# A change to a kernel

A Trainium2 kernel in raw Bass. Each change is traced through the code before it is run; then its result is given, and at the end why.

## The inputs

The reference program's inputs, by name, type and shape:

~~~text
x: float32 [6250, 128]
src: int32 [100000]
dst: int32 [100000]
edge_attr_16: float32 [100000, 16]
L0_gnn_Wq: float32 [128, 128]
L0_gnn_Wk: float32 [128, 128]
L0_gnn_Wv: float32 [128, 128]
L0_gnn_W0: float32 [128, 128]
L0_gnn_ln1_g: float32 [128]
L0_gnn_ln1_b: float32 [128]
L0_gnn_fc1_w: float32 [128, 512]
L0_gnn_fc1_b: float32 [512]
L0_gnn_fc2_w: float32 [512, 128]
L0_gnn_fc2_b: float32 [128]
L0_gnn_ln2_g: float32 [128]
L0_gnn_ln2_b: float32 [128]
L1_gnn_req_emb: float32 [1, 16]
L1_gnn_W1f: float32 [160, 128]
L1_gnn_b1f: float32 [128]
L1_gnn_W2f: float32 [128, 128]
L1_gnn_b2f: float32 [128]
L1_gnn_W1b: float32 [160, 128]
L1_gnn_b1b: float32 [128]
L1_gnn_W2b: float32 [128, 128]
L1_gnn_b2b: float32 [128]
L1_gnn_Wu: float32 [128, 128]
L1_gnn_bu: float32 [128]
L1_gnn_eps: float32 [1]
~~~

## The kernel

This version passes the check below. Parts that the changes do not touch are left out, as marked.

~~~python
from contextlib import ExitStack
import concourse.bass as bass
from concourse import mybir
F32 = mybir.dt.float32
BF16 = mybir.dt.bfloat16
I32 = mybir.dt.int32
ALU = mybir.AluOpType
ACT = mybir.ActivationFunctionType
AX_X = mybir.AxisListType.X
ds = bass.ds
P = 128
N = 6250
D = 128
E = 100000
H = 8
DH = D // H
FF = 512
FC = FF // P
EA = 16
HALF = E // 2
EPS = 1e-5
BIG = 1e30
AW = DH + 1
RW = H * AW
QKV = 3 * D
W = P
G = 14
CH = G * P
NW = N + W
PIECES = ((0, 4), (4, 3), (7, 4), (11, 3))
NP_ = len(PIECES)
PVA = 7
HW = H * G
RING = 4
TE = 112
NB0 = -(-E // CH)
ALL0 = (NB0 + 1) * CH
DB = CH + 2
DC = G + 2
LEAD = 2 * RING
ITERS0 = -(-(NB0 + N // W - LEAD) // RING)
assert RING * ITERS0 + LEAD + 4 <= TE <= P
BLK = -(-HALF // CH)
NB = 2 * BLK
# ... lines 45 to 47 left out
SKIP = NB * CH - (BASE1 + HALF)
HEAD1 = HALF - (CH - SKIP)
END1 = NB * CH
TF = 6
# ... lines 52 to 54 left out
EG = 7
KE = EG * EA
KR = KE - EA
EN = EG * D
NE = G // EG
MAGIC = 1.5 * 2 ** 23
FAR = 1e5
BASE = 8
LATE = 3 + 2 * (EG - 1)
EP, EQ = 80, 625
PT, PG = 49, 7
PGROUPS = PT // PG
PN = P * PT
FULL = N // PT
LAST = N - FULL * PT
assert PT == PG * PGROUPS and FULL == P - 1
WHOLE = 112
TAB = PN + W
def gnn_kernel(nc, x, src, dst, ea, wq, wk, wv, w0, ln1g, ln1b, fc1w, fc1b, fc2w, fc2b, ln2g, ln2b,
               req, w1f, b1f, w2f, b2f, w1b, b1b, w2b, b2b, wu, bu, eps, out):
    with ExitStack() as ctx:
        def dram(name, shape, dt):
            return nc.dram_tensor(name, shape, dt, kind="Internal").ap()
        def sb(name, shape, dt=F32):
            return ctx.enter_context(nc.sbuf_tensor(name, shape, dt))
        def sem(name):
            return ctx.enter_context(nc.semaphore(name))
# ... lines 82 to 91 left out
        xs = sb("xs", [P, PT * D])
        nodes = sb("nodes", [P, NW])
        identw = sb("identw", [P, 2 * P])
        ident = identw[:, 0:P]
        iota_row = sb("iota_row", [P, P])
        iota_col = sb("iota_col", [P, 1])
        ones = sb("ones", [P, P])
        w0_sb = sb("w0_sb", [P, D])
        fc1_sb = sb("fc1_sb", [P, FF])
        fc2_sb = sb("fc2_sb", [P, FC, D])
# ... lines 102 to 104 left out
        g2_rows = sb("g2_rows", [P, D])
        b2_row = sb("b2_row", [1, D])
# ... lines 107 to 122 left out
        ARENA = 32864
        arena = sb("arena", [P, ARENA])
        top = [0]
        def carve(n, start=None):
            if start is not None:
                top[0] = start
            a = arena[:, top[0]:top[0] + n]
            top[0] += n
            assert top[0] <= ARENA, top[0]
            return a
# ... lines 133 to 168 left out
        KVR = 3
# ... lines 170 to 176 left out
        FW = 2304
# ... lines 178 to 204 left out
        def node_buf(n):
            a = xs[:, used[0]:used[0] + n]
            used[0] += n
            assert used[0] <= PT * D
            return a
        xw = node_buf(RING * D)
# ... lines 211 to 214 left out
        h1Tr = node_buf(W)
        ffT = node_buf(FC * W)
        tq = node_buf(D)
        s3 = node_buf(D)
        x1 = node_buf(D)
        x1T = node_buf(W)
        sh = node_buf(RING * W)
# ... lines 222 to 224 left out
        mv = [node_buf(2) for _ in range(3)]
        neg = [node_buf(1) for _ in range(3)]
        lnv = [node_buf(1) for _ in range(3)]
        rstd = [node_buf(1) for _ in range(3)]
# ... lines 229 to 232 left out
        ps = ctx.enter_context(nc.psum_tensor("ps", [P, 8 * 512], F32))
        def bank(b, n=1):
            return ps[:, b * 512:(b + n) * 512]
# ... lines 236 to 242 left out
        s_pre = sem("s_pre"); s_d0 = sem("s_d0"); s_arr = sem("s_arr"); s_ea = sem("s_ea");
        s_mark = sem("s_mark"); s_markf = sem("s_markf"); s_markb = sem("s_markb")
        s_tab = sem("s_tab"); s_turn = sem("s_turn"); s_tab0 = sem("s_tab0")
        s_tabo = sem("s_tabo"); s_tabi = sem("s_tabi")
        s_dv = sem("s_dv"); s_wq = sem("s_wq"); s_init = sem("s_init")
        l_ix = [sem(f"l_ix{k}") for k in range(RING)]
        l_ld = [sem(f"l_ld{k}") for k in range(RING)]
        l_db = sem("l_db")
        l_qw = [sem(f"l_qw{k}") for k in range(2)]
        l_g = [[sem(f"l_g{u}_{k}") for k in range(NP_)] for u in range(RING)]
        l_hot = sem("l_hot"); l_sq = sem("l_sq"); l_hT = sem("l_hT"); l_q = sem("l_q"); l_prod = sem("l_prod")
        l_dif = sem("l_dif"); l_penl = sem("l_penl"); l_dcr = sem("l_dcr"); l_paqc = sem("l_paqc")
        l_ml = sem("l_ml"); l_lr = sem("l_lr"); l_xy = sem("l_xy"); l_cd = sem("l_cd"); l_d = sem("l_d"); l_e = sem("l_e")
        l_pva = sem("l_pva"); l_pvb = sem("l_pvb"); l_agg = sem("l_agg"); l_cur = sem("l_cur"); l_av = sem("l_av")
        l_ra = sem("l_ra"); l_avT = sem("l_avT"); l_over = sem("l_over")
        l_xw = [sem(f"l_xw{k}") for k in range(RING)]
        l_dd = sem("l_dd"); s_move = sem("s_move"); n_xn = sem("n_xn"); n_tq = sem("n_tq"); n_emb = sem("n_emb"); n_res = sem("n_res"); n_v1 = sem("n_v1"); n_n1 = sem("n_n1")
        n_hTp = sem("n_hTp"); n_hT = sem("n_hT"); n_xT = sem("n_xT"); n_fcp = sem("n_fcp"); n_f1s = sem("n_f1s")
        n_v2 = sem("n_v2"); n_s2 = sem("n_s2"); n_s3 = sem("n_s3"); n_v3 = sem("n_v3"); n_x1 = sem("n_x1")
        n_yp = sem("n_yp"); n_ys = sem("n_ys"); n_yo = sem("n_yo"); n_yfree = sem("n_yfree")
        n_b1 = sem("n_b1"); n_b1s = sem("n_b1s"); n_fc1 = sem("n_fc1"); n_al = sem("n_al")
        m_zero = sem("m_zero"); m_y = sem("m_y")
        m_ld = [sem(f"m_ld{k}") for k in range(RING)]
        m_at = [sem(f"m_at{k}") for k in range(RING)]
        m_ix = [sem(f"m_ix{k}") for k in range(RING)]
# ... lines 268 to 276 left out
        v3 = lambda a, b: a.rearrange("p (b c) -> p b c", b=b)
# ... lines 278 to 281 left out
        def bases(eng, *pairs):
            for s_, lag in pairs:
                eng.sem_inc(s_, BASE - lag)
        def counter(eng, name, start):
            c = eng.alloc_register(name)
            eng.reg_mov(c, start)
            return c
        def passes4(eng, one_pass, n, depth=3):
            for c in range(RING):
                one_pass(c, *(c - k if c >= k else None for k in range(depth + 1)))
            with eng.Fori(0, n) as i:
                for c in range(RING):
                    one_pass(c, *(i * RING + (c + RING - k) for k in range(depth + 1)))
            for c in range(depth):
                one_pass(c, *(n * RING + (c + RING - k) if k > c else None for k in range(depth + 1)))
        def passes8(eng, one_pass, n):
            for c in range(LEAD):
                one_pass(c % RING, *(c - k if c >= k else None for k in range(9)))
            with eng.Fori(0, n) as i:
                for c in range(RING):
                    one_pass(c, *(i * RING + (c + LEAD - k) for k in range(9)))
            for c in range(8):
                one_pass(c % RING, *(n * RING + (c + LEAD - k) if k > c else None for k in range(9)))
        def linker(eng, s_):
            made = eng.alloc_register("made")
            eng.reg_mov(made, 0)
            def link(ins, apart=False):
                ins.then_inc(s_, 1)
                eng.reg_add(made, made, 1)
                if apart:
                    eng.wait_ge(s_, 1)
                eng.wait_ge(s_, made)
            return link
        @block.sync
        def _(sp):
# ... lines 317 to 330 left out
            def store_rows(i):
                u = slots[i][0]
                sp.wait_ge(s_ca, acts(i * PG + PG - 1))
                sp.wait_ge(s_cv, vecs(i * PG + PG - 1))
                sp.dma_start(by_row(kvq_tab, i * PG, PG), kvst_s[:, u, :, :]).then_inc(s_kvo[u], 16)
            entry0 = lambda chunk, f, top_: sp.value_load(tab_sb[0][0:1, ds(chunk + f * TE, 1)], min_val=0, max_val=top_)
            by_lane = lambda a: a.rearrange("(p g) -> p g", g=G)
            def load_index(chunk, r):
                off = entry0(chunk, 0, NB * CH)
                sp.dma_start(v3(idx, RING)[:, r, :], by_lane(i0[ds(off, CH)])).then_inc(l_ix[r], 16)
            def load_heads(chunk, r):
                off = entry0(chunk, 0, NB * CH)
                sp.dma_start(v3(dcol, RING)[:, r, 0:G], by_lane(d0[ds(off, CH)])).then_inc(l_ld[r], 16)
                sp.dma_start(v3(dcol, RING)[:, r, G:DC], by_lane(d0[ds(off + G, CH)])[:, 0:2]).then_inc(l_ld[r], 16)
            def load_line(chunk):
                off = entry0(chunk, 0, NB * CH)
                sp.dma_start(dstb, d0[ds(off, DB)].rearrange("(a n) -> a n", a=1).to_broadcast([P, DB])).then_inc(l_db, 16)
            def load_queries(chunk, u):
                base = entry0(chunk, 1, N)
                sp.dma_start(v3(qwin, 2)[:, u, :], kvq_tab[ds(base, W), 2 * D:QKV]).then_inc(l_qw[u], 16)
            def first_loads():
                sp.wait_ge(s_tab0, 2)
                sp.wait_ge(s_arr, 16 * 3)
                sp.wait_ge(s_d0, 48)
                for c in range(RING):
                    off = sp.value_load(tab_sb[0][0:1, ds(c, 1)], min_val=0, max_val=NB * CH)
                    sp.dma_start(v3(idx, RING)[:, c, :], by_lane(i0[ds(off, CH)])).then_inc(l_ix[c], 16)
                    if c == 0:
                        sp.dma_start(dstb, d0[ds(off, DB)].rearrange("(a n) -> a n", a=1).to_broadcast([P, DB])).then_inc(l_db, 16)
                    if c < 2:
                        sp.dma_start(v3(dcol, RING)[:, c, 0:G], by_lane(d0[ds(off, CH)])).then_inc(l_ld[c], 16)
                        sp.dma_start(v3(dcol, RING)[:, c, G:DC], by_lane(d0[ds(off + G, CH)])[:, 0:2]).then_inc(l_ld[c], 16)
# ... lines 363 to 385 left out
            def load_features(chunk, r):
                base = entry0(chunk, 2, N - W)
                sp.dma_start(v3(xw, RING)[:, r, :], x[ds(base, W), :]).then_inc(l_xw[r], 16)
                lower = entry0(chunk, 3, W)
                sp.dma_start(v3(sh, RING)[:, r, :], moves[ds(lower, P), :]).then_inc(l_xw[r], 16)
            def store_y(chunk, u):
                base = entry0(chunk, 1, N)
                sp.wait_ge(s_init, 3)
                sp.wait_ge(n_ys, turned8)
                sp.wait_ge(s_init, 3)
                sp.wait_ge(n_yo, written)
                sp.sem_inc(n_yfree, 1)
                sp.dma_start(y_tab.rearrange("(n w) d -> n (w d)", w=2)[ds(base, W), :], v3(yst, 2)[:, u, :]).then_inc(n_yo, 16)
                sp.reg_add(written, written, 16)
            def load_chunk(chunk, r):
                off = sp.value_load(tab_sb[1][0:1, ds(TF * chunk, 1)], min_val=0, max_val=NB * CH)
                rows_at = sp.value_load(tab_sb[1][0:1, ds(TF * chunk + 5, 1)], min_val=0, max_val=E - CH)
                sp.dma_start(v3(eat, RING)[:, r, :], ea[ds(rows_at, CH), :].rearrange("(p g) f -> p (g f)", g=G)).then_inc(m_at[r], 16)
                sp.dma_start(v3(idx1, RING)[:, r, :], i1[ds(off, CH)].rearrange("(p g) -> p g", g=G)).then_inc(m_ix[r], 16)
                sp.dma_start(v3(dcol1, RING)[:, r, :], d1[ds(off, CH)].rearrange("(p g) -> p g", g=G)).then_inc(m_ld[r], 16)
            def sp_edges(r, new, a_, b_, c_, e_, f_, g_, h_, k_):
                u = r % 2
                if new is not None:
# ... lines 409 to 416 left out
                    sp.wait_ge(l_hT, formed)
                    load_line(new + 3)
                    sp.wait_ge(s_arr, 16 * 3)
                    sp.wait_ge(l_ml, ended)
                    load_index(new + 4, r)
                if new is None and a_ is not None:
                    sp.wait_ge(s_tabi, 48)
                    for c in range(RING):
                        load_chunk(c, c)
                if b_ is not None:
                    sp.wait_ge(s_tab0, 3)
                    sp.wait_ge(s_move, 32)
                    if g_ is not None:
                        sp.wait_ge(l_cd, seen)
                    load_features(b_, (r + 2) % RING)
                if k_ is not None:
                    store_y(k_, u)
                for c in (ended, picked, formed, seen, turned8):
                    sp.reg_add(c, c, 1)
                sp.reg_add(asked, asked, NP_)
                if type(new) is int and new < RING:
                    late_loads(new)
                if new is not None and r == RING - 1:
                    sp.reg_add(all_i, all_i, 16)
                    sp.reg_add(all_l, all_l, 64)
# ... lines 442 to 444 left out
            def late_loads(c):
                if c == 0:
# ... lines 447 to 451 left out
                    sp.dma_start(fc1_sb[:, :], fc1w).then_inc(s_wn, 16)
                    sp.dma_start(fc2_sb[:, :, :], fc2w.rearrange("(c p) d -> p c d", p=P)).then_inc(s_wn, 16)
                if c == 1:
                    sp.wait_ge(s_tabo, 48)
                    sp.dma_start(tab_sb[1][:, :], tab1.rearrange("(a e) f -> a (e f)", a=1)).then_inc(s_tabi, 16)
                    sp.dma_start(nj[1][:, :], neg1.rearrange("(a e) -> a e", a=1).to_broadcast([P, TE])).then_inc(s_tabi, 16)
                    sp.dma_start(way_sb[:, :], ways.rearrange("(a e) f -> a (e f)", a=1).to_broadcast([P, 2 * TE])).then_inc(s_tabi, 16)
                    sp.dma_start(g2_rows[:, :], row(ln2g).to_broadcast([P, D])).then_inc(s_wn, 16)
                    sp.dma_start(b2_row[:, :], row(ln2b)).then_inc(s_wn, 16)
                    sp.dma_start(fc1b_sb[:, :], fc1b.rearrange("(c p) -> p c", p=P), allow_slow_non_contiguous=True).then_inc(s_wn, 16)
                    for k, t in enumerate((ln1g, ln1b, fc2b)):
                        sp.dma_start(ln1_cols[:, k:k + 1], t.rearrange("(p a) -> p a", a=1)).then_inc(s_wn, 16)
# ... lines 464 to 482 left out
            for r in range(RING):
                sp.wait_ge(s_init, 3)
                sp.wait_ge(l_ix[r], all_i)
                sp.wait_ge(l_ld[r], all_d if r < 2 else all_f)
            sp.wait_ge(s_init, 3)
            sp.wait_ge(l_db, all_l)
            sp.wait_ge(l_qw[0], all_e)
            sp.wait_ge(l_qw[1], all_e)
            sp.sem_inc(l_over, 1)
            sp.wait_ge(s_init, 3)
            sp.wait_ge(n_yo, written)
            sp.sem_inc(m_y, 1)
# ... lines 495 to 500 left out
            sp.sem_inc(f_dma, 32)
            def sp_msgs(r, new, a_, b_, c_):
                u = r % 2
                if new is not None:
# ... lines 505 to 526 left out
        def _(pool):
            g = nc.gpsimd
            g.memset(identw[:, :], 0.0).then_inc(s_const, 1)
            g.memset(ones[:, :], 1.0).then_inc(s_const, 1)
            pool.wait_ge(s_const, 2)
            g.affine_select(out=identw[:, :], in_=identw[:, :], compare_op=ALU.not_equal, fill=1.0, base=0,
                            pattern=[[-1, 2 * P]], channel_multiplier=1).then_inc(s_const, 1)
            g.iota(iota_row[:, :], [[1, P]], base=0, channel_multiplier=0, allow_small_or_imprecise_dtypes=True).then_inc(s_const, 1)
            g.iota(iota_col[:, :], [[0, 1]], base=0, channel_multiplier=1, allow_small_or_imprecise_dtypes=True).then_inc(s_const, 1)
            g.iota(iota_r, [[RING, 64]], base=0, channel_multiplier=0, allow_small_or_imprecise_dtypes=True).then_inc(s_const, 1)
            g.memset(fill, 0.0).then_inc(s_pool, 1)
            pool.wait_ge(s_pool, 1)
# ... lines 539 to 547 left out
            pool.dma_start(d0[1:1 + E].rearrange("(h p c) -> p h c", h=2, c=EQ), v3(dstf, 2)[0:EP]).then_inc(s_d0, 16)
            def by_edge(to, fills, halves):
                for a0, a1 in ((HALF, BASE1), (LAST1, LAST1 + SKIP), (END1, ALL1)):
                    pool.dma_start(one(to[a0:a1]), fills(a1 - a0)).then_inc(s_ea, 16)
                pool.dma_start(to[0:HALF].rearrange("(p c) -> p c", c=EQ), halves[0:EP, 0, :]).then_inc(s_ea, 16)
                full, part = divmod(HEAD1, EQ)
                pool.dma_start(to[BASE1:BASE1 + full * EQ].rearrange("(p c) -> p c", c=EQ), halves[0:full, 1, :]).then_inc(s_ea, 16)
                pool.dma_start(one(to[BASE1 + full * EQ:BASE1 + HEAD1]), halves[full:full + 1, 1, 0:part]).then_inc(s_ea, 16)
                rest = LAST1 + SKIP + EQ - part
                pool.dma_start(one(to[LAST1 + SKIP:rest]), halves[full:full + 1, 1, part:EQ]).then_inc(s_ea, 16)
                pool.dma_start(to[rest:END1].rearrange("(p c) -> p c", c=EQ), halves[full + 1:EP, 1, :]).then_inc(s_ea, 16)
# ... lines 559 to 632 left out
            def gather_edges(r):
                pool.wait_ge(l_over, 4)
                pool.wait_ge(m_ix[r], landed)
                pool.wait_ge(m_agg, slot_free)
                for k, (s0, n) in enumerate(PIECES):
                    for t in range(s0, s0 + n):
                        g.indirect_dma_start(yg_s[:, r, t, :], None, y_tab,
                                             bass.IndirectOffsetOnAxis(ap=v3(idx1, RING)[:, r, t:t + 1], axis=0)).then_inc(m_g[r][k], 16)
                pool.reg_add(slot_free, slot_free, 1)
            def gather_ring():
                for r in range(RING):
                    gather_edges(r)
                pool.reg_add(landed, landed, 16)
# ... lines 646 to 653 left out
            def load_marks(at, start, n):
                starts = dst[start:start + n * CH].rearrange("(b c) -> c b", c=CH)[0:1, :]
                act.dma_start(marki[:, at:at + n], starts, allow_slow_non_contiguous=True).then_inc(s_mark, 16)
            def load_mark(at, start):
                act.dma_start(marki[:, at:at + 1], one(dst[start:start + 1])).then_inc(s_mark, 16)
# ... lines 659 to 667 left out
            def act_first(i):
                act.wait_ge(s_xTp, i + 1)
                a.activation(v3(xT, 2)[:, i % 2, :], bank(0, 2)[:, 0:PG * P], ACT.Copy).then_inc(s_xT, 1)
# ... lines 671 to 727 left out
            def asked_from(chunk):
                return not (type(chunk) is int and chunk < 2)
            def penalties(u, r):
                act.wait_ge(l_dif, plus1)
                steps = v3(dif0, 2)[:, u, :]
                a.activation(v3(pen, RING)[:, r, :], steps, ACT.Copy, scale=-BIG)
                a.activation(v3(penl, RING)[:, r, 0:HW].rearrange("p (h g) -> p h g", h=H)[:, :, 1:G],
                             steps[:, None, 1:G].to_broadcast([P, H, G - 1]), ACT.Copy, scale=-BIG).then_inc(l_penl, 1)
                act.reg_add(plus1, plus1, 1)
            def unit(at):
                link(a.activation(lnv[at], mv[at][:, 1:2], ACT.Ln, bias=eps_ln[:, :]))
                return a.activation(rstd[at], lnv[at], ACT.Exp, scale=-0.5)
            def normalised(to, rows_, at):
                link(unit(at))
                link(a.activation(shift[at], neg[at], ACT.Identity, scale=rstd[at]))
                return a.activation(to, rows_, ACT.Identity, scale=rstd[at], bias=shift[at])
# ... lines 744 to 839 left out
            def act_rows(chunk, r, before):
                u = r % 2
                act.wait_ge(m_ld[r], landed_)
                act.wait_ge(m_hot, before)
                a.activation(dcr1, v3(dcol1, RING)[:, r, :], ACT.Identity, bias=nj[1][:, ds(chunk, 1)]).then_inc(m_dcr, 1)
                a.activation(v3(sel, 2)[:, u, :], way_sb[:, ds(chunk * 2, 2)], ACT.Copy).then_inc(m_sel, 1)
            def act_attr(u, made_):
                act.wait_ge(m_eTp, made_)
                a.activation(v3(eaT, 2)[0:KE, u, :], bank(4)[0:KE, 0:NE * P], ACT.Copy).then_inc(m_eT, 1)
            def act_relu(u, k):
                s0, n = PIECES[k]
                act.wait_ge(m_hid, mixed_)
                a.activation(yg_s[:, u, s0:s0 + n, :], yg_s[:, u, s0:s0 + n, :], ACT.Relu).then_inc(m_con, 1)
                act.reg_add(mixed_, mixed_, 1)
# ... lines 854 to 882 left out
        def _(pe):
# ... lines 884 to 889 left out
            def pe_first(i):
                pe.wait_ge(s_x[(i + 1) // 2], 16)
                if i == 0:
                    pe.wait_ge(s_xb[0], 32)
                if i == 1:
                    pe.wait_ge(s_xb[1], 16)
                if i:
                    pe.wait_ge(s_xT, i)
                for t in range(PG):
                    j = i * PG + t
                    last = tp(bank(0, 2)[:, t * P:(t + 1) * P], xs[:, j * D:(j + 1) * D], ident[:, :])
                last.then_inc(s_xTp, 1)
            def turn_table():
                pe.wait_ge(s_tab, 1)
                for f in range(2):
                    tp(bank(7)[0:1, (f + 1) * TE:(f + 2) * TE], tbe[0:TE, f:f + 1], ident[0:TE, 0:TE])
                mm(bank(7)[:, 3 * TE:4 * TE], ones[0:TE, :], diag[0:TE, :]).then_inc(s_turn, 1)
# ... lines 907 to 935 left out
            for k in range(2):
                mm(bank(2)[:, k * D:(k + 1) * D], w2u[:, k * D:(k + 1) * D], w2wu[:, 2 * D:3 * D])
            mm(bank(3)[0:2, 0:D], b2col[:, :], w2wu[:, 2 * D:3 * D]).then_inc(s_wmm, 1)
            pe.wait_ge(s_init, 3)
            pe.wait_ge(s_wcp, 4)
            n0 = pe.value_load(iters_sb[0:1, 0:1], min_val=1, max_val=ITERS0)
# ... lines 942 to 960 left out
            window = counter(pe, "pe_window", 16)
            def queries(u, k, again):
                s0, n = PIECES[k]
                if k == 0:
                    pe.wait_ge(s_init, 3)
                    pe.wait_ge(l_qw[u], window)
                    pe.wait_ge(l_hT, plus1)
                if again:
                    pe.wait_ge(l_prod, read_)
                    pe.reg_add(read_, read_, 1)
                for t in range(n):
                    last = mm(bank(k % 2)[:, t * D:(t + 1) * D], hotT_s[:, u, s0 + t, :], v3(qwin, 2)[:, u, :])
                last.then_inc(l_q, 1)
                if k == NP_ - 1:
                    pe.reg_add(plus1, plus1, 1)
                    if u:
                        pe.reg_add(window, window, 16)
            def pe_edges(r, new, a_, b_, c_, e_, f_, g_, h_, k_):
# ... lines 979 to 987 left out
                if type(new) is int and new == 6:
                    pe.wait_ge(n_fc1, 2)
                    pe.wait_ge(n_b1s, FC)
                if type(new) is int and new == 7:
                    pe.wait_ge(s_w4, 16 * LATE)
                if a_ is not None:
                    ends = ml_s[:, (r + 3) % RING, :, :]
                    pe.wait_ge(l_ml, minus1)
                    tp(left_right[0:H, 0:P], ends[:, :, G - 1], ident[:, :])
                    tp(left_right[0:H, P:2 * P], ends[:, :, 0], ident[:, :]).then_inc(l_lr, 1)
                if k_ is not None and not (type(k_) is int and k_ == 0):
                    pe.wait_ge(n_ys, minus9)
# ... lines 1000 to 1002 left out
                if k_ is not None:
                    pe.wait_ge(n_x1, minus8)
                    last = tp(bank(3)[:, W:2 * W], x1, ident[:, :])
                if g_ is not None or k_ is not None:
# ... lines 1007 to 1009 left out
                if e_ is not None:
                    pe.wait_ge(l_avT, minus4)
                    mm(seven[:, W:2 * W], aggT, w0_sb[:, :], start=True, stop=False)
                    pe.wait_ge(s_init, 3)
                    pe.wait_ge(l_xw[r], seen_x)
                    last = mm(seven[:, W:2 * W], v3(sh, RING)[:, r, :], v3(xw, RING)[:, r, :], start=False, stop=True)
# ... lines 1016 to 1030 left out
                if k_ is not None:
                    pe.wait_ge(n_xT, minus8)
                    pe.wait_ge(n_xn, minus8)
                    mm(bank(3)[:, 2 * W:4 * W], x1T, w1x[:, :]).then_inc(n_yp, 1)
                if b_ is not None:
                    pe.wait_ge(l_hot, minus2)
                    if c_ is not None:
                        pe.wait_ge(l_cur, minus3)
                    pe.wait_ge(l_pva, minus2)
                    for t in range(G):
                        if t == PVA:
                            pe.wait_ge(l_pvb, minus2)
                        last = mm(sums, hot_s[:, u, t, :], contrib_s[:, u, t * RW:(t + 1) * RW], start=(t == 0), stop=(t == G - 1))
                    last.then_inc(l_agg, 1)
                pe.wait_ge(s_init, 3)
                if h_ is not None:
                    pe.wait_ge(n_s3, minus7)
                if b_ is not None:
                    pe.wait_ge(l_d, minus2)
                if c_ is not None:
                    pe.wait_ge(l_av, minus3)
                if a_ is not None:
                    pe.wait_ge(l_xy, minus1)
                    tp(six[:, 0:H], xb[0:H, 0:P], ident[0:H, 0:H])
                    last = tp(six[:, H:2 * H], yb[0:H, 1:P + 1], ident[0:H, 0:H])
                if c_ is not None:
                    last = mm(six[0:1, 2 * H:2 * H + RW], uc[:, w:w + 1], cur_s[:, w, :])
                    if new is not None or e_ is not None:
                        pe.wait_ge(n_res, now)
                    tp(seven[:, 0:W], av, ident[:, :]).then_inc(l_ra, 1)
                if g_ is not None:
                    mm(six[:, 3 * W:4 * W], v3(sh, RING)[:, (r + 2) % RING, :], v3(xw, RING)[:, (r + 2) % RING, :], start=True, stop=False)
                    mm(six[:, 3 * W:4 * W], ones[0:1, :], b2_row[0:1, :], start=False, stop=True)
                    pe.wait_ge(n_f1s, minus6)
                    for c in range(FC):
                        mm(six[:, 2 * W:3 * W], v3(ffT, FC)[:, c, :], fc2_sb[:, c, :], start=(c == 0), stop=False)
                    last = mm(six[:, 2 * W:3 * W], h1Tr, ident[:, :], start=False, stop=True)
                if a_ is not None or c_ is not None or g_ is not None:
                    last.then_inc(l_cd, 1)
                if new is not None:
                    queries(w, 0, True)
                    queries(w, 1, True)
                for c in (now, minus1, minus2, minus3, minus4, minus6, minus7, minus8, minus9):
                    pe.reg_add(c, c, 1)
            for k in range(2):
                queries(0, k, False)
            passes8(pe, pe_edges, n0)
            mm(bank(1)[0:1, 0:1], ones[:, 0:1], ones[:, 0:1]).then_inc(l_over, 1)
            pe.wait_ge(l_over, 4)
            pe.wait_ge(s_w3, 32)
            pe.wait_ge(s_w4, 16 * LATE)
            pe.wait_ge(s_tabi, 48)
            n1 = pe.value_load(iters_sb[0:1, 1:2], min_val=1, max_val=ITERS1)
# ... lines 1084 to 1095 left out
            def attr_T(r):
                pe.wait_ge(m_at[r], landed_)
                for k in range(NE):
                    last = tp(bank(4)[0:KE, k * P:(k + 1) * P], eat_s[:, r, k * KE:(k + 1) * KE], ident[:, :])
                last.then_inc(m_eTp, 1)
            def attr(u, j, way):
                s0, n = PIECES[j]
                k, a0 = divmod(s0, EG)
                mm(bank(j)[:, 0:n * D], eaT_s[:, u, k * P:(k + 1) * P], w1blk[:, ds(way + a0 * D, n * D)]).then_inc(m_u, 1)
            def pe_msgs(r, new, a_, b_, c_):
                u = r % 2
                w = 1 - u
# ... lines 1108 to 1122 left out
                if a_ is not None:
# ... lines 1124 to 1130 left out
                    mm(to, w2u[:, 2 * D:3 * D], nodes[:, ds(base, W)], start=False, stop=False)
                    mm(to, dbu[:, :], deg[0:2, ds(base, W)], start=False, stop=True).then_inc(f_o, 1)
                if b_ is not None:
                    pe.wait_ge(f_x, prev)
                    if c_ is not None:
                        pe.wait_ge(f_out, older)
                    tp(bank(5)[:, 0:D], outT, ident[:, :]).then_inc(f_tp, 1)
                if new is not None:
                    if r == 1:
# ... lines 1140 to 1154 left out
        def _(dve):
# ... lines 1156 to 1235 left out
            for i in range(PGROUPS):
# ... lines 1237 to 1243 left out
                if i == 2:
                    dve.wait_ge(s_turn, 1)
                    v.tensor_copy(tab_sb[0][0:1, 0:2 * TE], bank(7)[0:1, TE:3 * TE]).then_inc(s_tab0, 1)
                    link(v.tensor_copy(nj[0][:, :], bank(7)[:, 3 * TE:4 * TE]))
                    ts(njc[:, :], nj[0][:, :], iota_col[:, :], None, ALU.subtract).then_inc(s_tab0, 1)
            bases(dve, (n_tq, 0), (n_v1, 0), (n_v2, 0), (n_v3, 0), (n_s3, 0))
            bases(dve, (l_hot, 0), (l_prod, 0), (l_dif, 0), (l_ml, 0), (l_xy, 0), (l_d, 0), (l_pva, 0), (l_pvb, 0), (l_av, 0))
# ... lines 1251 to 1260 left out
            dve.wait_ge(s_wq, 3)
            dve.wait_ge(s_init, 3)
            n0 = dve.value_load(iters_sb[0:1, 0:1], min_val=1, max_val=ITERS0)
            now = counter(dve, "dve_now", BASE + 1)
            minus1 = counter(dve, "dve_minus1", BASE)
            minus2 = counter(dve, "dve_minus2", BASE - 1)
            minus3 = counter(dve, "dve_minus3", BASE - 2)
            minus4 = counter(dve, "dve_minus4", BASE - 3)
            minus6 = counter(dve, "dve_minus6", BASE - 5)
            minus7 = counter(dve, "dve_minus7", BASE - 6)
            minus8 = counter(dve, "dve_minus8", BASE - 7)
            piece_ = counter(dve, "dve_piece", BASE + 1)
            landed4 = counter(dve, "dve_landed4", 16 * 4)
            landed3 = counter(dve, "dve_landed3", 16 * 3)
            landed_h = counter(dve, "dve_landed_h", 32)
            kv_s = kv.rearrange("p (u g d) -> p u g d", u=RING, g=G)
            hot_s = s_hot.rearrange("p (u g n) -> p u g n", u=2, g=G)
            contrib_s = contrib.rearrange("p (u g h w) -> p u g h w", u=2, g=G, h=H)
            dcol_s, dcr_s, paq_s = v3(dcol, RING), v3(dcr, 2), v3(paq, RING)
            pen_s, penl_s, sco_s, ml_s, fac_s, cur_s = v3(pen, RING), v3(penl, RING), v3(sco, RING), v3(ml, RING), v3(fac, RING), v3(cur, 2)
            scan, stt = v.tensor_tensor_scan, v.scalar_tensor_tensor
            byh = lambda t: t.rearrange("p (h g) -> p h g", h=H)
            def steps(u, r):
                dve.wait_ge(s_init, 3)
                dve.wait_ge(l_ld[r], landed_h)
                tt(v3(dif0, 2)[:, u, :], dcol_s[:, r, 1:DC], dcol_s[:, r, 0:DC - 1], ALU.subtract).then_inc(l_dif, 1)
                if r == RING - 1:
                    dve.reg_add(landed_h, landed_h, 32)
            def scores(r, k):
                s0, n = PIECES[k]
                keys = kv_s[:, r, s0:s0 + n, 0:D]
                dve.wait_ge(l_g[r][k], landed4 if n == 4 else landed3)
                dve.wait_ge(l_q, piece_)
                tt(keys, v3(bank(k % 2)[:, 0:n * D], n), keys, ALU.mult).then_inc(l_prod, 1)
                dve.wait_ge(l_prod, piece_)
                done = v.tensor_reduce(sco_s[:, r, :].rearrange("p (h g) -> p g h", h=H)[:, s0:s0 + n, :],
                                       keys.rearrange("p g (h w) -> p g h w", h=H), AX_X, ALU.add)
                if k == NP_ - 1:
                    link(done)
                dve.reg_add(piece_, piece_, 1)
            def local_max(r):
                fl, pl = mx[0], penl_s[:, r, :]
                dve.wait_ge(l_penl, now)
                link(scan(fl, pl[:, 0:HW], sco_s[:, r, :], -BIG, op0=ALU.add, op1=ALU.max))
                scan(ml_s[:, r, ::-1], pl[:, HW:0:-1], fl[:, ::-1], -BIG, op0=ALU.add, op1=ALU.max).then_inc(l_ml, 1)
            def across(r):
                pa, qa = paq_s[0:H, r, 0:P], paq_s[0:H, r, P:2 * P]
                dve.wait_ge(l_lr, minus1)
                dve.wait_ge(n_res, minus1)
                link(v.tensor_copy(xb[0:H, 0:1], xb[0:H, P:P + 1]))
                scan(xb[0:H, 1:P + 1], pa, bank(4)[0:H, 0:P], xb[0:H, 0:1], op0=ALU.add, op1=ALU.max)
                scan(yb[0:H, 0:P][:, ::-1], qa[:, ::-1], bank(4)[0:H, P:2 * P][:, ::-1], -BIG, op0=ALU.add, op1=ALU.max).then_inc(l_xy, 1)
            def differences(r):
                pl, pn, sc, mb = penl_s[:, r, :], pen_s[:, r, :], sco_s[:, r, :], ml_s[:, r, :]
                m1, m2 = mx[1], mx[2]
                left, right = bank(6)[:, 0:H], bank(6)[:, H:2 * H]
                dve.wait_ge(l_cd, minus2)
                link(stt(byh(mb)[:, :, 0], left, pn[:, 0:1], byh(mb)[:, :, 0], ALU.add, ALU.max))
                link(scan(m1, pl[:, 0:HW], mb, -BIG, op0=ALU.add, op1=ALU.max))
                link(stt(byh(m1)[:, :, G - 1], right, pn[:, G:G + 1], byh(m1)[:, :, G - 1], ALU.add, ALU.max))
                link(scan(m2[:, ::-1], pl[:, HW:0:-1], m1[:, ::-1], -BIG, op0=ALU.add, op1=ALU.max))
                tt(dif, sc, m2, ALU.subtract)
                stt(dcar[0:1, :], left[0:1, :], pn[0:1, 0:1], byh(m2)[0:1, :, 0], ALU.add, ALU.subtract).then_inc(l_d, 1)
            def averages(u, r, c_):
                sums = cur_s[:, u, :].rearrange("p (h w) -> p h w", h=H)
                dve.wait_ge(l_cur, minus3)
                if not (type(c_) is int and c_ == 0):
                    dve.wait_ge(l_ra, minus4)
                    dve.wait_ge(l_cd, minus2)
                    link(stt(ctmp[0:1, :].rearrange("p (h w) -> p h w", h=H), bank(6)[0:1, 2 * H:2 * H + RW].rearrange("p (h w) -> p h w", h=H),
                             hot_s[0:1, u, 0, 0:1], fac_s[0:1, r, :, None].to_broadcast([1, H, AW]), ALU.mult, ALU.mult))
                    link(tt(cur_s[0:1, u, :], cur_s[0:1, u, :], ctmp[0:1, :], ALU.add))
                link(ts(rden, sums[:, :, DH], 1e-9, None, ALU.add))
                link(v.reciprocal(rden, rden))
                tt(av.rearrange("p (h w) -> p h w", h=H), sums[:, :, 0:DH], rden[:, :, None].to_broadcast([P, H, DH]), ALU.mult).then_inc(l_av, 1)
            def masks(u):
                dve.wait_ge(l_dcr, minus2)
                tt(hot_s[:, u, :, :], columns[:, None, :].to_broadcast([P, G, P]), dcr_s[:, u, :, None].to_broadcast([P, G, P]),
                   ALU.is_equal).then_inc(l_hot, 1)
            def weighted(u, r):
                for s0, s1, done in ((0, PVA, l_pva), (PVA, G, l_pvb)):
                    tt(contrib_s[:, u, s0:s1, :, 0:DH], kv_s[:, r, s0:s1, D:2 * D].rearrange("p g (h w) -> p g h w", h=H),
                       weights.rearrange("p (g h) -> p g h", g=G)[:, s0:s1, :, None].to_broadcast([P, s1 - s0, H, DH]), ALU.mult).then_inc(done, 1)
            def moments(at, rows_):
                link(v.bn_stats(stat[at], rows_), apart=True)
                return v.bn_aggr(mv[at], stat[at])
            def dve_edges(r, new, a_, b_, c_, e_, f_, g_, h_, k_):
                u = r % 2
                if type(new) is int and new == 5:
                    dve.wait_ge(n_b1, 1)
                    dve.wait_ge(s_wn, 16 * 9)
                    ts(fc1_sb[:, :], fc1_sb[:, :], ln1_cols[:, 0:1], None, ALU.mult).then_inc(n_fc1, 1)
                    tt(ln1_cols[:, 2:3], ln1_cols[:, 2:3], ln1_cols[:, 1:2], ALU.add).then_inc(n_fc1, 1)
                if new is not None:
                    scores(r, 0)
                if b_ is not None:
                    differences((r + 2) % RING)
                if f_ is not None:
                    dve.wait_ge(n_res, minus1)
                    if not (type(f_) is int and f_ == 0):
                        dve.wait_ge(n_n1, minus6)
                    link(moments(0, v3(res, 2)[:, 1 - u, :]))
                    ts(neg[0], mv[0][:, 0:1], -1.0, None, ALU.mult).then_inc(n_v1, 1)
                if new is not None:
                    scores(r, 1)
                if h_ is not None:
                    dve.wait_ge(l_cd, minus2)
                    moments(1, bank(6)[:, 2 * W:3 * W]).then_inc(n_v2, 1)
                    dve.wait_ge(n_v2, minus7)
                    stt(tq, bank(6)[:, 2 * W:3 * W], mv[1][:, 0:1], g2_rows[:, :], ALU.subtract, ALU.mult).then_inc(n_tq, 1)
                if new is not None:
                    steps(1 - u, (r + 1) % RING)
                if b_ is not None:
                    dve.wait_ge(l_e, minus2)
                    if a_ is not None:
                        dve.wait_ge(l_lr, minus1)
                    masks(u)
                    weighted(u, (r + 2) % RING)
                if h_ is not None:
                    dve.wait_ge(n_tq, minus7)
                    dve.wait_ge(n_s2, minus7)
                    if not (type(h_) is int and h_ == 0):
                        dve.wait_ge(n_x1, minus8)
                    stt(s3, tq, rstd[1], bank(6)[:, 3 * W:4 * W], ALU.mult, ALU.add).then_inc(n_s3, 1)
                    dve.wait_ge(n_s3, minus7)
                    link(moments(2, s3))
                    ts(neg[2], mv[2][:, 0:1], -1.0, None, ALU.mult).then_inc(n_v3, 1)
                if a_ is not None:
                    across((r + 3) % RING)
                if c_ is not None:
                    averages(1 - u, (r + 1) % RING, c_)
                if new is not None:
                    scores(r, 2)
                    scores(r, 3)
                    local_max(r)
                    if r == RING - 1:
                        dve.reg_add(landed4, landed4, 16 * 4)
                        dve.reg_add(landed3, landed3, 16 * 3)
                for c in (now, minus1, minus2, minus3, minus4, minus6, minus7, minus8):
                    dve.reg_add(c, c, 1)
            steps(0, 0)
            passes8(dve, dve_edges, n0)
            v.memset(mark[:, 0:1], 0.0).then_inc(l_over, 1)
# ... lines 1404 to 1418 left out
            def dve_hot(u, formed):
                dve.wait_ge(m_dcr, formed)
                link(tt(hot1_s[:, u, :, :], columns1[:, None, :].to_broadcast([P, G, W]), dcr1[:, :, None].to_broadcast([P, G, W]),
                        ALU.is_equal))
                v.tensor_reduce(v3(hsum, 2)[:, u, :], hot1_s[:, u, :, :].rearrange("p g n -> p n g"), AX_X, ALU.add).then_inc(m_hot, 1)
            def hidden_rows(u, j):
                s0, n = PIECES[j]
                dve.wait_ge(m_g[u][j], landed4 if n == 4 else landed3)
                dve.wait_ge(m_u, block_)
                rows_ = yg_s[:, u, s0:s0 + n, :]
                tt(rows_, v3(bank(j)[:, 0:n * D], n), rows_, ALU.add).then_inc(m_hid, 1)
                dve.reg_add(block_, block_, 1)
            def dve_msgs(r, new, a_, b_, c_):
                u = r % 2
                w = 1 - u
# ... lines 1434 to 1459 left out
                if c_ is not None:
                    dve.wait_ge(f_sd, older)
                    dve.wait_ge(f_dma, stored)
                    link(v.reciprocal(norm3[3], norm3[2]))
                    ts(v3(fout, 2)[:, w, :], bank(5)[:, 0:D], norm3[1][:, 0:1], norm3[3], ALU.subtract, ALU.mult).then_inc(f_out, 1)
                    dve.reg_add(stored, stored, 16)
                for c in (last_, now, next_, prev, older):
# ... lines 1467 to 1472 left out
_INS = ['x', 'src', 'dst', 'edge_attr_16', 'L0_gnn_Wq', 'L0_gnn_Wk', 'L0_gnn_Wv', 'L0_gnn_W0', 'L0_gnn_ln1_g',
# ... lines 1474 to 1476 left out
_OUTS = [((6250, 128), 'float32')]
def kernel(**inputs):
# ... lines 1479 to 1484 left out
    for name in _INS:
        a = _np.ascontiguousarray(inputs[name])
        arrays[f"in_{name}_dram"] = a
        args.append(nc.dram_tensor(f"in_{name}_dram", a.shape, _mybir.dt.from_np(a.dtype), kind="ExternalInput").ap())
    for i, (shape, dtype) in enumerate(_OUTS):
        dt = _mybir.dt.from_np(_np.dtype(dtype))
        args.append(nc.dram_tensor(f"out_{i}_dram", shape, dt, kind="ExternalOutput").ap())
# ... lines 1492 to 1496 left out
~~~

## The check

Each version is built for the chip and then run in the instruction-level simulator with its race detector on. The run must end, and the outputs must be finite and agree with the reference within bounds. A version can fail by a data race, a semaphore race, a deadlock, NaN or inf, wrong values, a read of memory that it has not written, or a refusal by the build. The simulator fills memory that was never written with NaN and refuses most reads of bytes that still belong to an earlier tile.

## Change 1, to the kernel above

~~~diff
--- before.py
+++ after.py
@@ -252,7 +252,7 @@
         l_g = [[sem(f"l_g{u}_{k}") for k in range(NP_)] for u in range(RING)]
         l_hot = sem("l_hot"); l_sq = sem("l_sq"); l_hT = sem("l_hT"); l_q = sem("l_q"); l_prod = sem("l_prod")
         l_dif = sem("l_dif"); l_penl = sem("l_penl"); l_dcr = sem("l_dcr"); l_paqc = sem("l_paqc")
-        l_ml = sem("l_ml"); l_lr = sem("l_lr"); l_xy = sem("l_xy"); l_cd = sem("l_cd"); l_d = sem("l_d"); l_e = sem("l_e")
+        l_ml = sem("l_ml"); l_lr = sem("l_lr"); l_xy = sem("l_xy"); n_fc2 = sem("n_fc2"); l_cd = sem("l_cd"); l_d = sem("l_d"); l_e = sem("l_e")
         l_pva = sem("l_pva"); l_pvb = sem("l_pvb"); l_agg = sem("l_agg"); l_cur = sem("l_cur"); l_av = sem("l_av")
         l_ra = sem("l_ra"); l_avT = sem("l_avT"); l_over = sem("l_over")
         l_xw = [sem(f"l_xw{k}") for k in range(RING)]
@@ -1042,8 +1042,11 @@
                             pe.wait_ge(l_pvb, minus2)
                         last = mm(sums, hot_s[:, u, t, :], contrib_s[:, u, t * RW:(t + 1) * RW], start=(t == 0), stop=(t == G - 1))
                     last.then_inc(l_agg, 1)
+                if new is not None:
+                    queries(w, 0, True)
+                drains = new is None
                 pe.wait_ge(s_init, 3)
-                if h_ is not None:
+                if h_ is not None and (a_ is not None or not drains):
                     pe.wait_ge(n_s3, minus7)
                 if b_ is not None:
                     pe.wait_ge(l_d, minus2)
@@ -1058,17 +1061,24 @@
                     if new is not None or e_ is not None:
                         pe.wait_ge(n_res, now)
                     tp(seven[:, 0:W], av, ident[:, :]).then_inc(l_ra, 1)
+                if drains and (a_ is not None or c_ is not None):
+                    last.then_inc(l_cd, 1)
                 if g_ is not None:
-                    mm(six[:, 3 * W:4 * W], v3(sh, RING)[:, (r + 2) % RING, :], v3(xw, RING)[:, (r + 2) % RING, :], start=True, stop=False)
-                    mm(six[:, 3 * W:4 * W], ones[0:1, :], b2_row[0:1, :], start=False, stop=True)
+                    to = bank(u) if drains else six
+                    if drains and h_ is not None:
+                        pe.wait_ge(s_init, 3)
+                        pe.wait_ge(n_s3, minus8)
+                    mm(to[:, 3 * W:4 * W], v3(sh, RING)[:, (r + 2) % RING, :], v3(xw, RING)[:, (r + 2) % RING, :], start=True, stop=False)
+                    mm(to[:, 3 * W:4 * W], ones[0:1, :], b2_row[0:1, :], start=False, stop=True)
                     pe.wait_ge(n_f1s, minus6)
                     for c in range(FC):
-                        mm(six[:, 2 * W:3 * W], v3(ffT, FC)[:, c, :], fc2_sb[:, c, :], start=(c == 0), stop=False)
-                    last = mm(six[:, 2 * W:3 * W], h1Tr, ident[:, :], start=False, stop=True)
-                if a_ is not None or c_ is not None or g_ is not None:
+                        mm(to[:, 2 * W:3 * W], v3(ffT, FC)[:, c, :], fc2_sb[:, c, :], start=(c == 0), stop=False)
+                    last = mm(to[:, 2 * W:3 * W], h1Tr, ident[:, :], start=False, stop=True)
+                    if drains:
+                        last.then_inc(n_fc2, 1)
+                if not drains and (a_ is not None or c_ is not None or g_ is not None):
                     last.then_inc(l_cd, 1)
                 if new is not None:
-                    queries(w, 0, True)
                     queries(w, 1, True)
                 for c in (now, minus1, minus2, minus3, minus4, minus6, minus7, minus8, minus9):
                     pe.reg_add(c, c, 1)
@@ -1270,6 +1280,7 @@
             minus7 = counter(dve, "dve_minus7", BASE - 6)
             minus8 = counter(dve, "dve_minus8", BASE - 7)
             piece_ = counter(dve, "dve_piece", BASE + 1)
+            drained = counter(dve, "dve_drained", 1)
             landed4 = counter(dve, "dve_landed4", 16 * 4)
             landed3 = counter(dve, "dve_landed3", 16 * 3)
             landed_h = counter(dve, "dve_landed_h", 32)
@@ -1351,44 +1362,73 @@
                     dve.wait_ge(s_wn, 16 * 9)
                     ts(fc1_sb[:, :], fc1_sb[:, :], ln1_cols[:, 0:1], None, ALU.mult).then_inc(n_fc1, 1)
                     tt(ln1_cols[:, 2:3], ln1_cols[:, 2:3], ln1_cols[:, 1:2], ALU.add).then_inc(n_fc1, 1)
-                if new is not None:
-                    scores(r, 0)
-                if b_ is not None:
-                    differences((r + 2) % RING)
-                if f_ is not None:
+                from_six = new is not None or a_ is not None
+                ffo = bank(6) if from_six else bank(1 - u)
+                def first_moments():
                     dve.wait_ge(n_res, minus1)
                     if not (type(f_) is int and f_ == 0):
                         dve.wait_ge(n_n1, minus6)
                     link(moments(0, v3(res, 2)[:, 1 - u, :]))
                     ts(neg[0], mv[0][:, 0:1], -1.0, None, ALU.mult).then_inc(n_v1, 1)
-                if new is not None:
-                    scores(r, 1)
-                if h_ is not None:
-                    dve.wait_ge(l_cd, minus2)
-                    moments(1, bank(6)[:, 2 * W:3 * W]).then_inc(n_v2, 1)
+                def second_centred():
+                    if from_six:
+                        dve.wait_ge(l_cd, minus2)
+                    else:
+                        dve.wait_ge(n_fc2, drained)
+                        dve.reg_add(drained, drained, 1)
+                    moments(1, ffo[:, 2 * W:3 * W]).then_inc(n_v2, 1)
                     dve.wait_ge(n_v2, minus7)
-                    stt(tq, bank(6)[:, 2 * W:3 * W], mv[1][:, 0:1], g2_rows[:, :], ALU.subtract, ALU.mult).then_inc(n_tq, 1)
-                if new is not None:
-                    steps(1 - u, (r + 1) % RING)
-                if b_ is not None:
-                    dve.wait_ge(l_e, minus2)
-                    if a_ is not None:
-                        dve.wait_ge(l_lr, minus1)
-                    masks(u)
-                    weighted(u, (r + 2) % RING)
-                if h_ is not None:
+                    stt(tq, ffo[:, 2 * W:3 * W], mv[1][:, 0:1], g2_rows[:, :], ALU.subtract, ALU.mult).then_inc(n_tq, 1)
+                def second_sum():
                     dve.wait_ge(n_tq, minus7)
                     dve.wait_ge(n_s2, minus7)
                     if not (type(h_) is int and h_ == 0):
                         dve.wait_ge(n_x1, minus8)
-                    stt(s3, tq, rstd[1], bank(6)[:, 3 * W:4 * W], ALU.mult, ALU.add).then_inc(n_s3, 1)
+                    stt(s3, tq, rstd[1], ffo[:, 3 * W:4 * W], ALU.mult, ALU.add).then_inc(n_s3, 1)
                     dve.wait_ge(n_s3, minus7)
                     link(moments(2, s3))
                     ts(neg[2], mv[2][:, 0:1], -1.0, None, ALU.mult).then_inc(n_v3, 1)
-                if a_ is not None:
-                    across((r + 3) % RING)
-                if c_ is not None:
-                    averages(1 - u, (r + 1) % RING, c_)
+                if new is None:
+                    if b_ is not None:
+                        dve.wait_ge(l_agg, minus4)
+                        if a_ is not None:
+                            dve.wait_ge(l_lr, minus1)
+                        masks(u)
+                        differences((r + 2) % RING)
+                        dve.wait_ge(l_e, minus2)
+                        weighted(u, (r + 2) % RING)
+                    if a_ is not None:
+                        across((r + 3) % RING)
+                    if h_ is not None:
+                        second_centred()
+                    if c_ is not None:
+                        averages(1 - u, (r + 1) % RING, c_)
+                    if f_ is not None:
+                        first_moments()
+                    if h_ is not None:
+                        second_sum()
+                else:
+                    scores(r, 0)
+                    if b_ is not None:
+                        differences((r + 2) % RING)
+                    if f_ is not None:
+                        first_moments()
+                    scores(r, 1)
+                    if h_ is not None:
+                        second_centred()
+                    steps(1 - u, (r + 1) % RING)
+                    if b_ is not None:
+                        dve.wait_ge(l_e, minus2)
+                        if a_ is not None:
+                            dve.wait_ge(l_lr, minus1)
+                        masks(u)
+                        weighted(u, (r + 2) % RING)
+                    if h_ is not None:
+                        second_sum()
+                    if a_ is not None:
+                        across((r + 3) % RING)
+                    if c_ is not None:
+                        averages(1 - u, (r + 1) % RING, c_)
                 if new is not None:
                     scores(r, 2)
                     scores(r, 3)
~~~

### Trace

1. The diff, hunk by hunk.
- Semaphore list: adds `n_fc2`.
- `pe_edges`: `queries(w, 0, True)` moves from the end of the pass to just after the `l_agg` matmuls (bank 0, `l_q`, `l_prod`, `l_hT`).
- `pe_edges`: `drains = new is None`. The wait on `n_s3` at `minus7` is dropped in drain passes without `a_`.
- `pe_edges`: in a drain, `l_cd` is incremented after the `a_`/`c_` work and before the `g_` matmuls. Those then write `bank(u)` columns 256..511 instead of bank 6, after a wait on `n_s3` at `minus8`, and end in `n_fc2`.
- `dve_edges` setup: adds `drained`, starting at 1.
- `dve_edges` body: `ffo` selects bank 6 or `bank(1 - u)`. In the drain, the masks, differences, across, averages and moments are reordered, with a new wait on `l_agg` at `minus4`.

2. Pass numbering. `passes8` hands `new, a_, b_, c_, e_, f_, g_, h_, k_` the lags 0 to 8. The tail runs c = 0..7 with `new` None throughout. There `a_` lives at c=0, `b_` at 0..1, `c_` at 0..2, `g_` at 0..5 and `h_` at 0..6. The slot is r = c, taken mod 4.

3. Does the new bank pair agree? At c=0 (u=0) the PE writes bank 0, and DVE at c=1 (u=1) reads `bank(1 - u)`, bank 0. At c=1 the PE writes bank 1, which c=2 reads. At c=5 the PE writes bank 1, read at c=6. DVE at c=0 has `a_`, so `from_six` holds and it reads bank 6, which the last steady pass wrote. `n_fc2` gets six increments (c=0..5), and DVE waits for 1..6 at c=1..6. The pairing is exact, with one producer and a monotone count.

4. Is bank 0 free at c=0? The last steady pass still has DVE reading banks 0 and 1 in `scores(r, 2)` and `scores(r, 3)`. At c=0 the PE executes `pe.wait_ge(l_xy, minus1)`, and `across` stands after those scores on the DVE queue; its scan waits behind a `link`. That closes the bank conflict. For c=2, bank 0 was last read by `second_sum` at c=1. `minus8` names the previous pass's `n_s3`, because DVE's own `n_s3` value for a pass equals `minus7` (2+7=9 at pass 7, over base 8). Closed.

5. Bank 6 without the `minus7` wait. At c=0 `a_` is live, so the wait stays and covers the bank 6 reads by `second_sum`. At c=1 the PE writes only `six[0:1, 2 * H:2 * H + RW]`, after `l_d` and `l_av`, which follow DVE's `differences` and `averages`. At c=2 `l_av` alone is enough. No conflict appears.

6. Does moving `queries(w, 0)` make a cycle? Its `l_prod` wait counts pieces: the first waited call serves piece 2 against piece 0's read, so this call needs `scores(r, 2)` of the same pass. On DVE that follows `averages` and `across`. Their PE inputs are `l_lr` of this pass, already given above, `l_cd` of the prior pass (`differences` reads ends transposed one pass earlier), and `l_ra` at `minus4`, also prior. `l_e`, `n_s2`, `l_cur` and `l_hT` come through lines of `act_edges` that are left out; `l_agg` is already given. No printed line closes a cycle.

7. DVE drain order. `masks(u)` now precedes `differences`; it overwrites `hot_s[u]`, whose last reader is the PE sum two passes back. If `l_agg` starts from 8 (that line is left out), its value after pass p is 7+p, and `minus4` at pass p is 5+p, the sum of pass p-2. That is the right reader. `weighted` still waits on `l_e`.

8. Who else used `l_cd`? The printed waits are DVE's at `minus2` and the one in `sp_edges`: `if g_ is not None: sp.wait_ge(l_cd, seen)`, followed by `load_features(b_, (r + 2) % RING)`. DVE's remaining drain uses are `differences` at c=0,1 and `averages` up to c=2, plus the bank 6 moments at c=0. `l_cd` still rises at c=0,1,2, so no waiter starves. The later drain waits of `h_` went to `n_fc2`.

9. What did the sync engine's wait protect? `load_features` writes `v3(xw, RING)[:, (r + 2) % RING, :]` and the same slot of `sh`. The `g_` matmul of that same pass reads `v3(sh, RING)[:, (r + 2) % RING, :]` and `v3(xw, RING)[:, (r + 2) % RING, :]`. With numbers: at pass 6 (r=2) the PE's `g_` is chunk 0 in slot 0, and SP loads chunk 4 into slot 0. So the load must follow the `g_` read of the same pass. Before the change that was `l_cd` of pass p, raised by the last matmul of the `g_` block. The start of `seen` is left out, but a value naming an earlier pass would leave the passing code unordered in every steady pass, so `seen` names this pass.

10. Run the tail under that wait. At c=0 both `b_` and `g_` are live on SP; slot (0+2)=2. The PE performs the `a_`/`c_` transposes, then `last.then_inc(l_cd, 1)`, and only afterwards issues the matmul on `xw` and `sh` slot 2. SP, having met `seen`, issues DMAs into exactly slot 2 of both. At c=1 the same happens with slot 3.

11. Could some other line order them? SP's remaining waits before the load are `s_tab0` at 3 and `s_move` at 32, long met; lines 409 to 416 stand under `if new is not None` and do not run here. On the PE, the waits between `l_cd` and the matmul are `s_init` and `n_s3` at `minus8`; neither comes after or before this load by any printed line. `l_xw` is waited by `e_`, for an earlier load of another slot. The later `n_fc2` is read only by DVE. Nothing orders PE read against DMA write. The Trainium skill's page on the big picture says engines run in parallel and meet only through semaphores, so queue positions give nothing.

12. Weighing. The banks, `n_fc2` counts and new DVE order hold. The early `l_cd` releases slots 2 and 3 of `xw` and `sh` before the `g_` matmuls read them, on every run of the tail. The left-out ScalarE order is a lesser doubt about a hang. The forecast is a data race between the feature load and the residual matmul at the first drain pass.

Verdict before the run: it fails with a data race (chance of passing: 6 in 100).

### Result

The version failed with a data race.

~~~text
RaceCondition: Single-core race (core 0)
WRITE(xs) without proper synchronization with prior op READ(xs) which is PE instruction #2932, but this WRITE is only synchronized with PE instructions through #2930. The current op is SDMA packets on HWDGE queue of SP (qSPDynamicHW) engines 0,1,2,3,4,5,6,7,8,9,10,11,12,13,14,15 (#508 on engine 0).
Prior Instruction I-6939 :  PE Matmult wait:S[n_s3]>=R[PE_pe_minus8] out=[dt.float32@ps_set+384:[[4096, 128], [1, 128]]] in=[dt.float32@xs_set+256:[[6272, 128], [1, 128]], dt.float32@xs_set+2560:[[6272, 128], [1, 128]]] start_tensor_calc=True stop_tensor_calc=False tile_size=(128, 128) tile_position=(0, 0) 
Current Instruction I-1795 :  SP DMACopy out=[dt.float32@xs_set+256:[[6272, 128], [1, 128]], R64[SP_bcreg0_lo:SP_bcreg0_hi]] in=[dt.float32@in_x_dram_set:R[SP_tmp_1793][[128, 128], [1, 128]], R64[SP_bcreg0_lo:SP_bcreg0_hi]] queue=qSPDynamicHW mode=Copy oob_is_err=True cce_op=AluOpType.bypass single_packet=False ant_dge_precooked=True  update:S[l_xw2]+=16
~~~

## Trying a fix

Step 10 found it: SP's write to `xs`+256, slot 2 of `xw`, updating `l_xw2`, is ordered only through PE #2930, while the residual matmul reading that slot is #2932. The drain's load needs `n_fc2` of its own pass; `sh` and slot 3 need it too.

~~~diff
--- before.py
+++ after.py
@@ -429,4 +429,6 @@
                     if g_ is not None:
                         sp.wait_ge(l_cd, seen)
+                        if new is None:
+                            sp.wait_ge(n_fc2, 1 if a_ is not None else 2)
                     load_features(b_, (r + 2) % RING)
                 if k_ is not None:
~~~

`n_fc2` starts at zero and rises once per drain pass, after the reads of `xw` and `sh`. Counts 1 and 2 therefore cover slots 2 and 3. Before the change SP also waited for these matmuls here, so a new cycle is unlikely. The remaining risk is an `l_cd` wait or another ordering in the left-out ScalarE lines, hidden until now by this race. That risk is moderate; the printed banks and counts hold. Chance of passing: 85 in 100.

The patched version passed the check.

The run confirms that waiting for `n_fc2` at 1 and 2 removes the reported race and that no hang follows; the patched version was not run on a chip. The forecast's "rises once per drain pass" is false: it rises at c=0..5 only. The cure keeps the change. It gives up overlap of those loads with the fc2 matmuls. The `l_cd` wait beside it is redundant in the drain, as `n_fc2` rises later on PE.

## Why change 1 failed

A load into a reused slot must be ordered after the slot's last read, directly or through other waits; here that takes a wait for an increment at or after that read. The rule comes from the code and the message. In the passing kernel `l_cd` sat on the last matmul of the `g_` block, so it covered the reads of `xw` and `sh`.

Waiting for the increment on that block's last matmul is a cure, since the Trainium skill's TensorE page has matmuls complete in program order. A chip could be harmed too: the DMA could replace chunk rows before the matmul reads them (not run).

The trace in hindsight. Steps 9 to 11 decided it: the slot arithmetic, the early `l_cd`, and the absence of any other order between PE and SP.

Step 10 has one false detail: "performs the `a_`/`c_` transposes, then `last.then_inc(l_cd, 1)`". At c=0 `last` is the `uc` matmul, so the increment precedes the `av` transpose; the gap of two between the message's PE numbers fits that. Step 1's "after the `a_`/`c_` work" has the same fault. The race follows either way. Step 11's lists are short for the same reason and one more: the `n_res` wait before the `av` transpose also lies between the increment and the feature matmul, and SP also waits for `s_tabi` at 48 at c=0. Neither holds the load back until the read, so its conclusion stands.

Step 7 names the wrong last reader of `hot_s[u]`. In the pass before, `averages(1 - u, (r + 1) % RING, c_)` reads `hot_s[0:1, u, 0, 0:1]` of that same slot, later than the PE sum. That read is on DVE and inside a `link`, so the new order still holds.

The failing run bears on the doubt over the unprinted start of `seen`: the wait gave no order past the early increment. Steps 4 to 7 and 9 leaned on left-out starts or ScalarE lines. The trace's lesser doubt about a hang is answered in the simulator by the patched version, which keeps the drain order. No second fault showed.

To carry over. When a semaphore increment is moved earlier past some instructions, list every waiter on every engine, including those that issue DMAs into a reused slot, and check whether each relied on the reads or writes that now follow it.
